# Vision transformer with re-attention, tree layer, and top-two mixture of experts

A Trainium2 kernel in raw Bass, and a series of changes to it. Each change is traced through the code, then its result is given.

`phase1` walks eight rounds of 288 tokens: `A_STEPS` embed the patches and run the first attention, and `B_STEPS` run the tree layer, the second attention, the shared expert and the routing. `rounds` issues round 0's A steps, then a `Fori` loop in which `MIXED` interleaves A of round i with B of round i - 1, then the last round's B steps. All engines follow this step order, each in its own stream, and within the steps only explicit semaphores order them; a `Signal` turns a round and an offset into the count to wait for. Results are spilled to `spill_h` and `spill_x` in DRAM by DMAs of the sync engine. `phase2` loads the spills, scatters rows to expert slots, runs the experts tile by tile over a ring of three buffers, gathers the results and stores the output.

## The inputs

The reference program's inputs, by name, type and shape:

~~~text
x: float32 [64, 3, 96, 96]
L0_tok_ln1_w: float32 [768]
L0_tok_W: float32 [256, 768]
L0_tok_ln2_w: float32 [256]
L0_attn_w_qkv: float32 [256, 3072]
L0_attn_reattn_w: float32 [16, 16]
L0_attn_ln_gamma: float32 [16]
L0_attn_ln_beta: float32 [16]
L0_attn_w_out: float32 [1024, 256]
L0_attn_b_out: float32 [256]
L0_ffn_W_in: float32 [2040, 256]
L0_ffn_b_in: float32 [2040]
L0_ffn_W_out: float32 [256, 2040]
L1_attn_w_in: float32 [768, 256]
L1_attn_b_in: float32 [768]
L1_attn_w_out: float32 [256, 256]
L1_attn_b_out: float32 [256]
L1_ffn_gate_w: float32 [256, 16]
L1_ffn_gate_b: float32 [16]
L1_ffn_w1: float32 [16, 256, 352]
L1_ffn_b1: float32 [16, 352]
L1_ffn_w3: float32 [16, 256, 352]
L1_ffn_b3: float32 [16, 352]
L1_ffn_w2: float32 [16, 352, 256]
L1_ffn_b2: float32 [16, 256]
L1_ffn_sw1: float32 [256, 704]
L1_ffn_sb1: float32 [704]
L1_ffn_sw3: float32 [256, 704]
L1_ffn_sb3: float32 [704]
L1_ffn_sw2: float32 [704, 256]
L1_ffn_sb2: float32 [256]
~~~

## The kernel

This version passes the check below. Parts that the changes do not touch are left out, as marked.

~~~python
from contextlib import ExitStack
import numpy as np
import concourse.bass as bass
from concourse import mybir
F32 = mybir.dt.float32
BF16 = mybir.dt.bfloat16
I32 = mybir.dt.int32
U32 = mybir.dt.uint32
ALU = mybir.AluOpType
ACT = mybir.ActivationFunctionType
X = mybir.AxisListType.X
B, L, D = 64, 36, 256
T = B * L
PD = 768
KP = PD // 128
IB = 8
NB = B // IB
TB = IB * L
TT = 96
NT = TB // TT
PAIRS = IB // 2
PT = 2 * L
SLOT = 64
SP2 = SLOT + L
DC = D // 128
H = 16
DH = 64
INNER = H * DH
QC = INNER // 128
IG = 8
NG = (L + IG - 1) // IG
LAST = L - (NG - 1) * IG
TREES, NODES = 8, 256
FC = TREES * 2
E_, INTER = 16, 352
SH = 704
SC = (SH + 127) // 128
IC = (INTER + 127) // 128
SLOTS = T * 2
TILES = (SLOTS + E_ * 127) // 128
GT = T // TT
SETUP = 27
# ... lines 43 to 48 left out
COLS, CW = layout([("ident", 128), ("ones", 128), ("pair", PT), ("own", 2), ("query", IG),
                   ("head4", 4), ("right", 2), ("below", TT), ("below16", E_), ("iota", E_),
                   ("half", 4), ("pos", NT * D), ("minushalf", L), ("starts", TILES)])
def constants():
    c = np.zeros((128, CW), np.float32)
    def put(name, a):
        at, w = COLS[name]
        c[:a.shape[0], at:at + w] = a
# ... lines 57 to 68 left out
    put("iota", np.tile(np.arange(E_), (128, 1)))
    put("minushalf", np.full((128, L), -0.5))
    put("starts", np.tile(128 * np.arange(TILES), (128, 1)))
# ... lines 72 to 86 left out
    put("pos", np.tile(pos, (IB, 1)).reshape(NT, TT, D).transpose(1, 0, 2).reshape(TT, NT * D))
    return c, toward
def program(nc, dram, out_dram):
    ctx = ExitStack()
    with ctx:
        def sb(name, shape, dt=F32):
            return ctx.enter_context(nc.sbuf_tensor(name, shape, dt))
        def semaphore(name):
            return ctx.enter_context(nc.semaphore(name))
        spill_h = nc.dram_tensor("spill_h", [T, D], F32, kind="Internal").ap()
        spill_x = nc.dram_tensor("spill_x", [T, D], F32, kind="Internal").ap()
        slot_x = nc.dram_tensor("slot_x", [TILES * 128, D], F32, kind="Internal").ap()
        slot_y = nc.dram_tensor("slot_y", [TILES * 128, D], F32, kind="Internal").ap()
        bank = [ctx.enter_context(nc.psum_tensor(f"bank{i}", [128, 512], F32)) for i in range(8)]
# ... lines 101 to 105 left out
        def C(name, parts=128):
            at, w = COLS[name]
            return const[0:parts, at:at + w]
        phase1(nc, dram, bank, oh, gate, rank, load, const, C, spill_h, spill_x, slot_x, semaphore)
        phase2(nc, dram, out_dram, bank, oh, gate, rank, load, const, C, spill_h, spill_x, slot_x, slot_y, semaphore)
def wait_apart(eng, sem, value, passed):
    eng.wait_ge(sem, value)
    eng.sem_inc(passed, 1)
class Signal:
    def __init__(self, sem, per, start=0):
        self.sem, self.per, self.start = sem, per, start
    def at(self, rnd, k):
        return rnd * self.per + (self.start + k)
def phase1(nc, dram, bank, oh, gate, rank, load, const, C, spill_h, spill_x, slot_x, semaphore):
    ctx = ExitStack()
    with ctx:
        def sb(name, shape, dt=F32):
            return ctx.enter_context(nc.sbuf_tensor(name, shape, dt))
        def sig(name, per=1, start=0):
            return Signal(semaphore(name), per, start)
        w_tok = sb("w_tok", [128, KP, D])
        w_qkv = sb("w_qkv", [128, DC, 3 * INNER])
        w_out0 = sb("w_out0", [128, QC, D])
        w_tree = sb("w_tree", [128, DC, TREES * NODES])
        w_leaf = sb("w_leaf", [128, FC, D])
        w_in1 = sb("w_in1", [128, DC, 3 * D])
        w_out1 = sb("w_out1", [128, DC, D])
# ... lines 133 to 141 left out
        b_out0 = sb("b_out0", [128, DC])
        b_tree = sb("b_tree", [128, FC])
        b_tree2 = sb("b_tree2", [128, FC])
        b_in1 = sb("b_in1", [128, 6])
        b_k1 = sb("b_k1", [128, DC, 4])
# ... lines 147 to 211 left out
        weights_in = semaphore("weights_in")
        pe_passed = semaphore("pe_passed")
        dve_passed = semaphore("dve_passed")
        pool_passed = semaphore("pool_passed")
        made = semaphore("made")
# ... lines 217 to 225 left out
        emb_stats = sig("emb_stats", 2 * NT)
        emb_rstd = sig("emb_rstd", 2)
        emb_steps = sig("emb_steps", 3 * NT)
        statsA = sig("statsA", 2 * NT)
        rstdA = sig("rstdA", 2)
        xA_ready = sig("xA_ready", NT)
        xH_ready = sig("xH_ready", NT)
        xA_turned = sig("xA_turned", 1)
        xTA_ready = sig("xTA_ready", 2)
        qk_done = sig("qk_done", 2 * QC)
        qk_ready = sig("qk_ready", 2 * QC)
        xsum_ready = sig("xsum_ready", 1)
        vsum_done = sig("vsum_done", 1)
# ... lines 239 to 254 left out
        out0_T = sig("out0_T", 2)
        out0_turned = sig("out0_turned", 1)
        hM_ready = sig("hM_ready", NT)
        statsH = sig("statsH", 2 * NT)
        rstdH = sig("rstdH", 2)
        hB_ready = sig("hB_ready", 3 * NT)
        statsB = sig("statsB", 2 * 2 * NT)
        rstdB = sig("rstdB", 2 * 2)
        xB_ready = sig("xB_ready", 2 * NT)
        xB_turned = sig("xB_turned", 3)
        xTB_ready = sig("xTB_ready", 2 * 3)
        projB = sig("projB", 2 * 3)
        projB_T = sig("projB_T", 2 * 3)
        projB_turned = sig("projB_turned", 3)
        z_done = sig("z_done", FC)
        z_tanh = sig("z_tanh", FC)
        z_half = sig("z_half", FC)
        z_silu = sig("z_silu", FC)
        decided = sig("decided", TREES)
        path_done = sig("path_done", FC)
        leaf_ready = sig("leaf_ready", FC)
        qkv1_done = sig("qkv1_done", 6)
        q1_ready = sig("q1_ready", 2)
# ... lines 278 to 287 left out
        sh_silu = sig("sh_silu", SC)
        sh_up = sig("sh_up", SC)
        lg_done = sig("lg_done", NT)
        rt_steps = sig("rt_steps", 14 * NT)
        rt_exp = sig("rt_exp", NT)
        rank_done = sig("rank_done", NT)
        spilled_h = sig("spilled_h", 16, 16)
        spilled_x = sig("spilled_x", 16, 16)
        zeroed = semaphore("zeroed")
        ranked = sig("ranked", 2 * NT)
        loads = [
            (const[:, :], dram["const"]), (w_tok[:, :, :], dram["w_tok"]), (w_qkv[:, :, :], dram["w_qkv"]),
            (w_out0[:, :, :], dram["w_out0"]), (w_tree[:, :, :], dram["w_tree"]), (w_leaf[:, :, :], dram["w_leaf"]),
            (w_in1[:, :, :], dram["w_in1"]), (w_out1[:, :, :], dram["w_out1"]), (w_sh1[:, :, :], dram["w_sh1"]),
# ... lines 302 to 310 left out
        WEIGHTS = 16 * len(loads)
        ident = C("ident")
        A_STEPS = (["patch", "turnp", "embed", "turne", "ln2", "xA", "qk0", "qk1", "qk2", "qk3", "vsum", "S0", "V0", "T0"]
                   + ["M0", "S1", "W0", "V1", "T1", "M1", "S2", "W1", "V2", "T2", "M2", "S3", "W2", "V3", "T3", "M3", "W3"]
                   + ["outP", "outT", "outN", "outX"])
        B_STEPS = ([f"z{c}" for c in range(FC + 1)] + ["leafP0", "leafP1", "leafT", "leafN", "leafX", "q1a", "q1b", "q1c"]
                   + ["s1_0", "r1_0", "s1_1", "r1_1", "s1_2", "r1_2", "s1_3", "r1_3", "o1P", "o1T", "o1N", "o1X"]
                   + [f"sh{c}" for c in range(SC)] + ["rt0", "rt1", "rt2", "shP", "shT", "shN"])
        MIXED = """patch turnp embed z0 z1 turne z2 z3 z4 ln2 z5 z6 z7 z8 xA z9 z10 qk0 z11 qk1 z12 qk2 z13 z14 qk3 z15 vsum
            z16 S0 V0 T0 leafP0 M0 S1 leafP1 leafT W0 V1 T1 leafN M1 S2 leafX q1a q1b q1c W1 V2 T2 s1_0 M2 S3 r1_0 s1_1
            W2 V3 T3 r1_1 s1_2 M3 r1_2 s1_3 W3 r1_3 outP o1P o1T outT o1N outN o1X sh0 sh1 sh2 sh3 sh4 sh5 rt0 rt1 rt2
            shP shT shN outX""".split()
        assert [s for s in MIXED if s in A_STEPS] == A_STEPS and [s for s in MIXED if s in B_STEPS] == B_STEPS
        def rounds(eng, steps):
            for s in A_STEPS:
                steps(s, 0)
            with eng.Fori(1, NB) as i:
                for s in MIXED:
                    steps(s, i if s in A_STEPS else i - 1)
            for s in B_STEPS:
                steps(s, NB - 1)
        block = ctx.enter_context(nc.Block())
        @block.sync
        def _(sp):
            sp.sem_inc(spilled_h.sem, 16)
            sp.sem_inc(spilled_x.sem, 16)
            for dst, src in loads:
                sp.dma_start(dst, src).then_inc(weights_in, 16)
            sp.wait_ge(made, 1)
            for t in range(TILES):
                sp.dma_start(slot_x[t * 128:(t + 1) * 128, :], zero).then_inc(zeroed, 16)
            def steps(s, r):
                if s == "patch":
                    sp.wait_ge(patch_turned.sem, patch_turned.at(r, 0))
                    sp.dma_start(patch[:, :, :], dram["patches"][bass.ds(r * TT, TT), :, :]).then_inc(patch_in.sem, 16)
                if s == "o1X":
                    sp.wait_ge(xB_ready.sem, xB_ready.at(r, 2 * NT))
                    sp.dma_start(spill_x[bass.ds(r * TB, TB), :].rearrange("(j p) d -> p j d", p=TT),
                                 xB[:, :, :]).then_inc(spilled_x.sem, 16)
                if s == "shN":
                    sp.wait_ge(hB_ready.sem, hB_ready.at(r, 3 * NT))
                    sp.dma_start(spill_h[bass.ds(r * TB, TB), :].rearrange("(j p) d -> p j d", p=TT),
                                 hout).then_inc(spilled_h.sem, 16)
            rounds(sp, steps)
            sp.wait_ge(spilled_h.sem, spilled_h.at(NB, 0))
            sp.wait_ge(spilled_x.sem, spilled_x.at(NB, 0))
            sp.wait_ge(zeroed, 16 * TILES)
        @block.gpsimd
        def _(pool):
            minus = C("minushalf")
            def inverse_root(out, mid, var_ap, done, r, k, eps):
                nc.gpsimd.tensor_scalar(mid, var_ap, 1.0, eps, ALU.mult, ALU.add).then_inc(done.sem, 1)
                pool.wait_ge(done.sem, done.at(r, k + 1))
                n = mid.shape[-1]
                nc.gpsimd.tensor_tensor(out, mid, minus[0:mid.shape[0], 0:n], ALU.pow).then_inc(done.sem, 1)
            pool.wait_ge(weights_in, WEIGHTS)
            def steps(s, r):
                if s == "patch":
                    wait_apart(pool, patch_stats.sem, patch_stats.at(r, 3 * NT), pool_passed)
                    inverse_root(rsA[:, 1, :], rsA[:, 0, :], mvA[:, :, 1], patch_rstd, r, 0, 1e-5)
                if s == "ln2":
                    wait_apart(pool, emb_stats.sem, emb_stats.at(r, 2 * NT), pool_passed)
                    inverse_root(rsA[:, 1, :], rsA[:, 0, :], mvA[:, :, 1], emb_rstd, r, 0, 1e-5)
                if s == "ln2":
                    wait_apart(pool, statsA.sem, statsA.at(r, 2 * NT), pool_passed)
                    inverse_root(rsA[:, 1, :], rsA[:, 0, :], mvA[:, :, 1], rstdA, r, 0, 1e-5)
                if s[0] == "M":
                    p = int(s[1:])
                    wait_apart(pool, mixvar.sem, mixvar.at(r, p + 1), pool_passed)
                    nc.gpsimd.tensor_scalar(var[:, 1, :], var[:, 0, :], 1.0 / H, 1e-3,
                                            ALU.mult, ALU.add).then_inc(mix_rstd.sem, 1)
                    pool.wait_ge(mix_rstd.sem, mix_rstd.at(r, 3 * p + 1))
                    nc.gpsimd.tensor_tensor(var[:, 2, :], var[:, 1, :], minus[0:PT, 0:L], ALU.pow).then_inc(mix_rstd.sem, 1)
                    pool.wait_ge(mix_rstd.sem, mix_rstd.at(r, 3 * p + 2))
                    nc.gpsimd.tensor_tensor(own[:, :, :], var[:, 2, :].unsqueeze(1).to_broadcast([PT, 2, L]),
                                            C("own", PT).unsqueeze(2).to_broadcast([PT, 2, L]),
                                            ALU.mult).then_inc(mix_rstd.sem, 1)
                for g, name in enumerate(["outN", "leafN", "o1N"]):
                    if s == name:
                        st, rs, mv, done, k = (statsH, rsH, mvH, rstdH, 0) if g == 0 else (statsB, rsB, mvB, rstdB, g - 1)
                        wait_apart(pool, st.sem, st.at(r, 2 * NT * (k + 1)), pool_passed)
                        inverse_root(rs[:, 1, :], rs[:, 0, :], mv[:, :, 1], done, r, 2 * k, 1e-5)
            rounds(pool, steps)
        @block.scalar
        def _(act):
            def copy(dst, src, sem, **kw):
                nc.scalar.activation(dst, src, ACT.Identity, **kw).then_inc(sem.sem, 1)
            act.wait_ge(weights_in, WEIGHTS)
            act.wait_ge(made, SETUP)
            def turn_in(xT, turned, ready, r, k):
                act.wait_ge(turned.sem, turned.at(r, k + 1))
                for m in range(DC):
                    copy(xT[:, m, :], bank[(0 if xT is xTA else 5) + m][:, 0:TB], ready)
# ... lines 404 to 410 left out
            def steps(s, r):
# ... lines 412 to 447 left out
                if s[0] == "z" and s != f"z{FC}":
# ... lines 449 to 452 left out
                    copy(zb[:, c % 2, :], bank[5 + c % 2][:, 0:TB], z_half, scale=0.5, bias=b_tree2[:, c:c + 1])
                    act.wait_ge(z_half.sem, z_half.at(r, c + 1))
                    nc.scalar.activation(th[:, c % 2, :], zb[:, c % 2, :], ACT.Tanh).then_inc(z_tanh.sem, 1)
                if s == "leafP1":
                    glueB(r, 0, None)
# ... lines 458 to 481 left out
                if s[:2] == "sh" and s[2:].isdigit():
# ... lines 483 to 487 left out
                    else:
                        act.wait_ge(leaf_ready.sem, leaf_ready.at(r, FC))
                    copy(zb[0:n, c % 2, :], bank[5][0:n, 0:TB], sh_half, scale=0.5, bias=b_sh12[0:n, c:c + 1])
                    act.wait_ge(sh_half.sem, sh_half.at(r, c + 1))
                    nc.scalar.activation(th[0:n, c % 2, :], zb[0:n, c % 2, :], ACT.Tanh).then_inc(sh_tanh.sem, 1)
                if s[:2] == "rt":
                    j = int(s[2:])
# ... lines 495 to 500 left out
        def _(pe):
            def project(dst, weight, x, cols, chunks, sig_, rows=None):
                for k in range(chunks):
                    n = 128 if rows is None else min(128, rows - 128 * k)
                    last = nc.tensor.matmul(dst, weight[0:n, k, cols], x[0:n, k, :], start=k == 0, stop=k == chunks - 1)
                last.then_inc(sig_.sem, 1)
            def turn_out(yT, b0, turned):
                for j in range(NT):
                    for m in range(DC):
                        last = nc.tensor.transpose(bank[b0 + j // 2][0:TT, (j % 2) * D + m * 128:(j % 2) * D + (m + 1) * 128],
                                                   yT[:, m, j * TT:(j + 1) * TT], ident)
                last.then_inc(turned.sem, 1)
            def turn_back(x, b0, turned):
                for j in range(NT):
                    for m in range(DC):
                        last = nc.tensor.transpose(bank[b0 + m][:, j * TT:(j + 1) * TT],
                                                   x[:, j, m * 128:(m + 1) * 128], ident[0:TT, 0:TT])
                last.then_inc(turned.sem, 1)
            pe.wait_ge(weights_in, WEIGHTS)
            pe.wait_ge(made, SETUP)
            def outB(r, g):
                pe.wait_ge(projB_T.sem, projB_T.at(r, 2 * g + 2))
                turn_out(yTB, 5, projB_turned)
            def backB(r, g):
                pe.wait_ge(xB_ready.sem, xB_ready.at(r, NT * (g + 1)))
                turn_back(xB, 5, xB_turned)
            def path(r, c):
                pe.wait_ge(decided.sem, decided.at(r, c // 2 + 1))
                if c:
                    pe.wait_ge(leaf_ready.sem, leaf_ready.at(r, c))
                nc.tensor.matmul(bank[7][:, 0:TB], toward[:, (c % 2) * 128:(c % 2 + 1) * 128], dec[:, :],
                                 start=True, stop=True).then_inc(path_done.sem, 1)
            def steps(s, r):
# ... lines 534 to 599 left out
                if s[0] == "M":
                    pe.wait_ge(v_ready.sem, v_ready.at(r, 2 * p + 2))
                    pe.wait_ge(sm_steps.sem, sm_steps.at(r, 5 * p + 5))
                    for c in range(NG):
                        w = IG if c < NG - 1 else LAST
                        dst = bank[3][0:PT, c * 128:(c + 1) * 128] if c < NG - 1 else bank[4][0:PT, 0:H * w]
                        mat = mix8[0:H * w, 0:w, :].rearrange("p i g -> p (i g)")
                        last = nc.tensor.matmul(dst, prob[0:H * w, c, :], mat, start=True, stop=True)
                    last.then_inc(mixed.sem, 1)
                if s[0] == "W":
# ... lines 610 to 621 left out
                if s == "outT":
                    pe.wait_ge(out0_T.sem, out0_T.at(r, 2))
                    turn_out(yTA, 0, out0_turned)
                if s == "outX":
                    if not isinstance(r, int):
                        pe.wait_ge(hB_ready.sem, hB_ready.at(r - 1, 3 * NT))
                    pe.wait_ge(xH_ready.sem, xH_ready.at(r, NT))
                    turn_back(xA, 5, xB_turned)
                if s[0] == "z" and s != f"z{FC}":
                    c = int(s[1:])
                    if c == 0:
                        pe.wait_ge(xTB_ready.sem, xTB_ready.at(r, 2))
                    if c >= 2:
                        pe.wait_ge(z_half.sem, z_half.at(r, c - 1))
                    project(bank[5 + c % 2][:, 0:TB], w_tree, xTB, slice(c * 128, (c + 1) * 128), DC, z_done)
                    if c:
                        path(r, c - 1)
                if s == f"z{FC}":
                    path(r, FC - 1)
                if s == "leafP0":
                    pe.wait_ge(leaf_ready.sem, leaf_ready.at(r, FC))
                    project(bank[5][:, 0:TB], w_leaf, big, slice(0, 128), FC, projB)
                if s == "leafP1":
                    project(bank[6][:, 0:TB], w_leaf, big, slice(128, 256), FC, projB)
                if s == "leafT":
                    outB(r, 0)
                if s == "leafX":
                    backB(r, 0)
                if s == "q1a":
                    pe.wait_ge(xTB_ready.sem, xTB_ready.at(r, 4))
                if s[:2] == "q1":
                    for c in {"a": (0, 1), "b": (2, 3), "c": (4, 5)}[s[2]]:
                        if c in (2, 3):
                            pe.wait_ge(q1_ready.sem, q1_ready.at(r, c - 1))
# ... lines 656 to 683 left out
                    pe.wait_ge(o1_ready.sem, o1_ready.at(r, PAIRS))
                    for m in range(DC):
                        project(bank[5 + m][:, 0:TB], w_out1, o1, slice(m * 128, (m + 1) * 128), DC, projB)
                if s == "o1T":
                    outB(r, 1)
                if s == "o1X":
                    backB(r, 1)
                if s[:2] == "sh" and s[2:].isdigit():
                    c = int(s[2:])
                    n = min(128, SH - 128 * c)
                    if c:
                        pe.wait_ge(sh_half.sem, sh_half.at(r, c))
                    else:
# ... lines 697 to 721 left out
        def _(dve):
# ... lines 723 to 734 left out
            for k in range(KP):
                step(v.tensor_scalar(w_tok[:, k, :], w_tok[:, k, :], g_ln1[:, k:k + 1], None, ALU.mult))
            step(v.tensor_reduce(wm[:, 0:1], wx[:, :], X, ALU.add, negate=True))
            step(v.tensor_scalar(wm[:, 1:2], wm[:, 0:1], 1.0 / H, None, ALU.mult))
            step(v.tensor_scalar(wx[:, :], wx[:, :], wm[:, 1:2], None, ALU.add))
            step(v.tensor_tensor(mix8[:, :, :], wx[:, :].unsqueeze(1).to_broadcast([128, IG, H]),
                                 C("query").unsqueeze(2).to_broadcast([128, IG, H]), ALU.mult))
            step(v.tensor_scalar(b_tree2[:, :], b_tree[:, :], 0.5, None, ALU.mult))
            step(v.tensor_scalar(b_sh12[:, :], b_sh1[:, :], 0.5, None, ALU.mult))
            for c in range(DC):
                step(v.tensor_scalar(b_k1[:, c, :], C("head4"), b_in1[:, 2 + c:3 + c], None, ALU.mult))
            step(v.tensor_scalar(b_q1[:, :], b_in1[:, 0:2], 0.25, None, ALU.mult))
            step(v.tensor_copy(toward[:, :], toward32))
            assert n[0] == SETUP, n[0]
            def stats(src, st, mv, j, sig_, r, k):
                v.bn_stats(st, src).then_inc(sig_.sem, 1)
                wait_apart(dve, sig_.sem, sig_.at(r, k + 1), dve_passed)
                v.bn_aggr(mv[:, j, :], st).then_inc(sig_.sem, 1)
            def norm(dst, src, mv, rs, j, sig_):
                v.tensor_scalar(dst, src, mv[:, j, 0:1], rs[:, 1, j:j + 1], ALU.subtract, ALU.mult).then_inc(sig_.sem, 1)
            def add(r, k, dst, old, base, turned, tk, sem):
                dve.wait_ge(turned.sem, turned.at(r, tk))
                for j in range(NT):
                    v.tensor_tensor(dst[:, j, :], bank[base + j // 2][0:TT, (j % 2) * D:(j % 2 + 1) * D],
                                    old[:, j, :], ALU.add).then_inc(sem.sem, 1)
            def normed(r, k, x, x_ready, src, ready, st, mv, rs, stats_, rstd):
                for j in range(NT):
                    dve.wait_ge(ready.sem, ready.at(r, NT * k + j + 1))
                    stats(src[:, j, :], st[:, j, :], mv, j, stats_, r, 2 * (NT * k + j))
                dve.wait_ge(stats_.sem, stats_.at(r, 2 * NT * (k + 1)))
                dve.wait_ge(rstd.sem, rstd.at(r, 2 * (k + 1)))
                for j in range(NT):
                    norm(x[:, j, :], src[:, j, :], mv, rs, j, x_ready)
            def steps(s, r):
                if s == "patch":
                    dve.wait_ge(patch_in.sem, patch_in.at(r, 16))
                    for j in range(NT):
                        for e in range(2):
                            v.bn_stats(stA[:, j, 6 * e:6 * e + 6], patch[:, j, 384 * e:384 * e + 384]).then_inc(patch_stats.sem, 1)
# ... lines 774 to 777 left out
                    for j in range(NT):
                        norm(patch[:, j, :], patch[:, j, :], mvA, rsA, j, patch_norm)
                if s == "ln2":
                    dve.wait_ge(emb_turned.sem, emb_turned.at(r, 1))
                    dve.wait_ge(patch_norm.sem, patch_norm.at(r, NT))
                    for j in range(NT):
                        src = bank[j // 2][0:TT, (j % 2) * D:(j % 2 + 1) * D]
                        stats(src, stA[:, j, 0:6], mvA, j, emb_stats, r, 2 * j)
                    dve.wait_ge(emb_stats.sem, emb_stats.at(r, 2 * NT))
                    dve.wait_ge(emb_rstd.sem, emb_rstd.at(r, 2))
# ... lines 788 to 790 left out
                    for j in range(NT):
                        dve.wait_ge(emb_steps.sem, emb_steps.at(r, j + 1))
                        v.tensor_tensor(hA[:, j, :], hA[:, j, :], g_ln2[:, :], ALU.mult).then_inc(emb_steps.sem, 1)
                    for j in range(NT):
                        dve.wait_ge(emb_steps.sem, emb_steps.at(r, NT + j + 1))
                        v.tensor_tensor(hA[:, j, :], hA[:, j, :], pos[:, j, :], ALU.add).then_inc(emb_steps.sem, 1)
                    for j in range(NT):
                        dve.wait_ge(emb_steps.sem, emb_steps.at(r, 2 * NT + j + 1))
# ... lines 799 to 836 left out
                if s[0] == "M":
# ... lines 838 to 840 left out
                    for part, (i0, i1) in enumerate(((0, 32), (32, L))):
                        n = i1 - i0
                        src = bank[3 + part][0:PT, 0:n * H].rearrange("q (i g) -> q g i", g=H)
                        v.tensor_tensor(att[:, :, :, i0:i1], src.unsqueeze(2).to_broadcast([PT, H, 2, n]),
                                        own[:, :, i0:i1].unsqueeze(1).to_broadcast([PT, H, 2, n]),
                                        ALU.mult).then_inc(att_ready.sem, 1)
                if s[0] == "W":
                    for half in range(2):
                        dve.wait_ge(av_done.sem, av_done.at(r, 2 * p + half + 1))
                        bias = vbias[:, 4 * half:4 * half + 4, 2 * p:2 * p + 2].unsqueeze(3).to_broadcast([128, 4, 2, L])
                        v.tensor_tensor(wide[:, 4 * half:4 * half + 4, p * PT:(p + 1) * PT].rearrange("q c (m l) -> q c m l", m=2),
                                        bank[3 + half][:, 0:4 * PT].rearrange("q (c m l) -> q c m l", c=4, m=2),
                                        bias, ALU.add).then_inc(av_ready.sem, 1)
                if s == "outN":
                    add(r, 0, hM, hA, 0, out0_turned, 1, hM_ready)
                    normed(r, 0, xA, xH_ready, hM, hM_ready, stH, mvH, rsH, statsH, rstdH)
                if s[0] == "z":
                    c = int(s[1:])
                    if c:
                        e = c - 1
                        dve.wait_ge(z_silu.sem, z_silu.at(r, e + 1))
                        dve.wait_ge(path_done.sem, path_done.at(r, e + 1))
                        if c == 9:
                            dve.wait_ge(spilled_h.sem, spilled_h.at(r, 0))
                        rights = C("right")[:, e % 2:e % 2 + 1]
                        v.scalar_tensor_tensor(big[:, e, :], bank[7][:, 0:TB], rights, zb[:, e % 2, :],
                                               ALU.is_equal, ALU.mult).then_inc(leaf_ready.sem, 1)
                    if c < FC and c % 2 == 0:
                        dve.wait_ge(z_half.sem, z_half.at(r, c + 1))
                        v.tensor_scalar(dec[:, :], zb[:, c % 2, :], 0.0, None, ALU.is_gt).then_inc(decided.sem, 1)
                    if c < FC:
                        dve.wait_ge(z_half.sem, z_half.at(r, c + 1))
                        dve.wait_ge(z_tanh.sem, z_tanh.at(r, c + 1))
                        if c % 2 == 0:
                            dve.wait_ge(decided.sem, decided.at(r, c // 2 + 1))
                        v.scalar_tensor_tensor(zb[:, c % 2, :], th[:, c % 2, :], 1.0, zb[:, c % 2, :],
                                               ALU.add, ALU.mult).then_inc(z_silu.sem, 1)
                if s == "leafN":
                    add(r, 0, hB, hM, 5, projB_turned, 1, hB_ready)
                    dve.wait_ge(spilled_x.sem, spilled_x.at(r, 0))
                    normed(r, 0, xB, xB_ready, hB, hB_ready, stB, mvB, rsB, statsB, rstdB)
                if s[:2] == "s1":
                    p = int(s[3:])
                    dve.wait_ge(sc1_done.sem, sc1_done.at(r, p + 1))
                    for b in range(2):
                        src = bank[5 + b][0:SP2, 0:8 * L].rearrange("q (h l) -> q h l", l=L)
                        v.tensor_reduce(m1[:, 0, 8 * b:8 * b + 8], src, X, ALU.max).then_inc(sm1_steps.sem, 1)
                    dve.wait_ge(sm1_steps.sem, sm1_steps.at(r, 8 * p + 2))
                    for b in range(2):
                        src = bank[5 + b][0:SP2, 0:8 * L].rearrange("q (h l) -> q h l", l=L)
                        v.tensor_tensor(e1[:, 8 * b:8 * b + 8, :], src,
                                        m1[:, 0, 8 * b:8 * b + 8].unsqueeze(2).to_broadcast([SP2, 8, L]),
                                        ALU.subtract).then_inc(sm1_steps.sem, 1)
                if s[:2] == "r1":
# ... lines 895 to 900 left out
                    for b in range(2):
                        bb = slice(8 * b, 8 * b + 8)
                        dst = r1[:, :, :].rearrange("q (c b a) d -> q b c a d", c=2, b=2)[:, b]
                        v.tensor_tensor(dst, m1[:, 1, bb].rearrange("q (c a) -> q c a", c=2).unsqueeze(3).to_broadcast([SP2, 2, 4, 16]),
                                        m1[:, 2, bb].rearrange("q (c a) -> q c a", c=2).unsqueeze(3).to_broadcast([SP2, 2, 4, 16]),
                                        ALU.mult).then_inc(sm1_steps.sem, 1)
                    dve.wait_ge(r1_turned.sem, r1_turned.at(r, p + 1))
                    dve.wait_ge(v1_ready.sem, v1_ready.at(r, 2))
                    tok = slice(p * PT, (p + 1) * PT)
                    v.tensor_tensor(o1[:, :, tok], v1[:, :, tok], bank[7][:, 0:2 * PT].rearrange("q (c t) -> q c t", c=DC),
                                    ALU.mult).then_inc(o1_ready.sem, 1)
                if s == "o1N":
                    add(r, 1, hB, hB, 5, projB_turned, 2, hB_ready)
                    normed(r, 1, xB, xB_ready, hB, hB_ready, stB, mvB, rsB, statsB, rstdB)
                if s[:2] == "sh" and s[2:].isdigit():
                    c = int(s[2:])
                    nn = min(128, SH - 128 * c)
                    dve.wait_ge(sh_half.sem, sh_half.at(r, c + 1))
                    dve.wait_ge(sh_tanh.sem, sh_tanh.at(r, c + 1))
                    v.scalar_tensor_tensor(zb[0:nn, c % 2, :], th[0:nn, c % 2, :], 1.0, zb[0:nn, c % 2, :],
                                           ALU.add, ALU.mult).then_inc(sh_silu.sem, 1)
                    dve.wait_ge(sh_silu.sem, sh_silu.at(r, c + 1))
                    dve.wait_ge(sh_done.sem, sh_done.at(r, 2 * c + 2))
                    if c == SC - 1:
                        dve.wait_ge(zeroed, 16 * TILES)
                    v.scalar_tensor_tensor(up[0:nn, c, :], bank[6][0:nn, 0:TB], b_sh3[0:nn, c:c + 1], zb[0:nn, c % 2, :],
                                           ALU.add, ALU.mult).then_inc(sh_up.sem, 1)
                if s[:2] == "rt":
                    route(r, int(s[2:]))
                if s == "shN":
                    add(r, 2, hout, hB, 5, projB_turned, 3, hB_ready)
            def two_images(full):
                return bass.AP(full.tensor, full.offset, [list(full.ap[0]), list(full.ap[1]), [SLOT, 2], [1, L]])
            def route(r, j):
                k = 14 * j
                at = [0]
                def do(ins):
                    at[0] += 1
                    ins.then_inc(rt_steps.sem, 1)
                def own_wait():
                    dve.wait_ge(rt_steps.sem, rt_steps.at(r, k + at[0]))
                g = r * NT + j
                dve.wait_ge(lg_done.sem, lg_done.at(r, j + 1))
                do(v.tensor_tensor(lg[:, 0, :], bank[7][0:TT, 0:E_], b_gate[:, :], ALU.add))
                wait_apart(dve, rt_steps.sem, rt_steps.at(r, k + at[0]), dve_passed)
                do(v.max(top[:, :], lg[:, 0, :]))
                own_wait()
                do(v.tensor_scalar(lg[:, 1, :], lg[:, 0, :], top[:, 0:1], None, ALU.subtract))
                do(v.max_index(topi[:, :], top[:, :], lg[:, 0, :]))
                own_wait()
                do(v.tensor_copy(topf[:, :], topi[:, 0:2]))
                own_wait()
                for e in range(2):
                    do(v.tensor_scalar(oh[:, e, bass.ds(g, 1), :].rearrange("q a e -> q (a e)"), C("iota", TT), topf[:, e:e + 1], None, ALU.is_equal))
                dve.wait_ge(rt_exp.sem, rt_exp.at(r, j + 1))
                do(v.tensor_reduce(gsum[:, 0:1], lg[:, 1, :], X, ALU.add))
                own_wait()
                do(v.tensor_tensor(both[:, :], oh[:, 0, bass.ds(g, 1), :].rearrange("q a e -> q (a e)"),
                                   oh[:, 1, bass.ds(g, 1), :].rearrange("q a e -> q (a e)"), ALU.add))
                assert at[0] == 9
                do(v.reciprocal(gsum[:, 1:2], gsum[:, 0:1]))
                own_wait()
                do(v.tensor_tensor(rk[:, :, :], oh[:, :, bass.ds(g, 1), :].rearrange("q b a e -> q b (a e)"),
                                   lg[:, 1, :].unsqueeze(1).to_broadcast([TT, 2, E_]), ALU.mult))
                own_wait()
                do(v.tensor_reduce(gsum[:, 2:4], rk[:, :, :], X, ALU.add))
                own_wait()
                do(v.tensor_scalar(gate[:, bass.ds(g, 1), :].rearrange("q a b -> q (a b)"), gsum[:, 2:4], gsum[:, 1:2], None, ALU.mult))
                dve.wait_ge(rank_done.sem, rank_done.at(r, j + 1))
                do(v.tensor_tensor(rk[:, :, :], oh[:, :, bass.ds(g, 1), :].rearrange("q b a e -> q b (a e)"),
                                   bank[7][0:TT, 64:64 + E_].unsqueeze(1).to_broadcast([TT, 2, E_]), ALU.mult))
                own_wait()
                assert at[0] == 14
                v.tensor_reduce(rank[:, :, bass.ds(g, 1)].rearrange("q b a -> q (b a)"), rk[:, :, :], X,
                                ALU.add).then_inc(ranked.sem, 1)
                v.tensor_tensor(load[:, :], load[:, :], both[:, :], ALU.add).then_inc(ranked.sem, 1)
                dve.wait_ge(ranked.sem, ranked.at(r, 2 * j + 2))
            rounds(dve, steps)
def phase2(nc, dram, out_dram, bank, oh, gate, rank, load, const, C, spill_h, spill_x, slot_x, slot_y, semaphore):
    ctx = ExitStack()
    with ctx:
        def sb(name, shape, dt=F32):
            return ctx.enter_context(nc.sbuf_tensor(name, shape, dt))
        RING = 3
        WE = 4 * INTER + 2 * D + 2 * IC
# ... lines 986 to 1007 left out
        h_in = semaphore("h_in")
        x_in = semaphore("x_in")
        counted = semaphore("counted")
        placed = semaphore("placed")
        offsets = semaphore("offsets")
        scattered = semaphore("scattered")
        w_in = [semaphore(f"w_in{i}") for i in range(RING)]
        xg_in = [semaphore(f"xg_in{i}") for i in range(RING)]
        xg_turned = semaphore("xg_turned")
        xgT_ready = semaphore("xgT_ready")
        up_done = semaphore("up_done")
        half_done = semaphore("half_done")
        tanh_done = semaphore("tanh_done")
        silu_done = semaphore("silu_done")
        a_ready = semaphore("a_ready")
        y_done = semaphore("y_done")
        y_ready = semaphore("y_ready")
        y_out = [semaphore(f"y_out{i}") for i in range(RING)]
        gathered = [semaphore(f"gathered{i}") for i in range(GT // 4)]
        added = semaphore("added")
        stored = semaphore("stored")
        PLACED = 13
# ... lines 1030 to 1055 left out
        def _(sp):
            sp.dma_start(x[:, :, :], spill_x.rearrange("(g p) d -> p g d", p=TT)).then_inc(x_in, 16)
            sp.dma_start(h[:, :, :], spill_h.rearrange("(g p) d -> p g d", p=TT)).then_inc(h_in, 16)
            sp.wait_ge(placed, PLACED)
            sp.wait_ge(scattered, 16 * 2 * GT)
            def tile(rnd, k):
                t = rnd * RING + k
                if not isinstance(rnd, int) or rnd:
                    sp.wait_ge(y_ready, t - RING + 1)
                e = sp.value_load(owneri[0:1, bass.ds(t, 1)], min_val=0, max_val=E_ - 1)
                sp.dma_start(xg[:, k, :], slot_x[bass.ds(t * 128, 128), :]).then_inc(xg_in[k], 16)
                sp.dma_start(we[:, k, :], dram["we"][bass.ds(e, 1), :, :].rearrange("a p n -> (a p) n")).then_inc(w_in[k], 16)
                sp.dma_start(w2b[:, k, :], dram["w2b"][bass.ds(e, 1), :, :].rearrange("a p n -> (a p) n")).then_inc(w_in[k], 16)
                sp.dma_start(b2[:, k, :], dram["b2"][bass.ds(e, 1), :].to_broadcast([128, D])).then_inc(w_in[k], 16)
            tiles(tile)(sp)
            for g in range(GT):
                sp.wait_ge(added, 2 * g + 2)
                sp.dma_start(out_dram[g * TT:(g + 1) * TT, :], h[:, g, :]).then_inc(stored, 16)
            sp.wait_ge(stored, 16 * GT)
        @block.gpsimd
        def _(pool):
            pool.wait_ge(x_in, 16)
            pool.wait_ge(placed, PLACED)
            for e in range(2):
                for g in range(GT):
                    nc.gpsimd.indirect_dma_start(
                        out=slot_x, out_offset=bass.IndirectOffsetOnAxis(ap=pos[:, e * GT + g:e * GT + g + 1], axis=0),
                        in_=x[:, g, :], in_offset=None).then_inc(scattered, 16)
            for k in range(RING):
                pool.wait_ge(y_out[k], 16 * (TILES // RING))
            for g in range(GT):
                for e in range(2):
                    nc.gpsimd.indirect_dma_start(
                        out=back[:, e * GT + g, :], out_offset=None, in_=slot_y,
                        in_offset=bass.IndirectOffsetOnAxis(ap=pos[:, e * GT + g:e * GT + g + 1], axis=0),
                    ).then_inc(gathered[g // 4], 16)
        @block.tensor
        def _(pe):
            nc.tensor.matmul(bank[0][0:E_, 0:128], load[:, :], C("ones", TT), start=True, stop=True).then_inc(counted, 1)
            pe.wait_ge(placed, 3)
            nc.tensor.matmul(bank[1][0:TT, 0:E_], padded[:, 0:TT], C("below16", E_), start=True, stop=True).then_inc(offsets, 1)
            pe.wait_ge(placed, PLACED)
            def turn(rnd, k):
                pe.wait_ge(xg_in[k], (rnd + 1) * 16)
                for m in range(DC):
                    last = nc.tensor.transpose(turned[:, m * 128:(m + 1) * 128], xg[:, k, m * 128:(m + 1) * 128], ident)
                last.then_inc(xg_turned, 1)
            def down(rnd, k):
                t = rnd * RING + k
                pe.wait_ge(a_ready, t * IC + IC)
                if not isinstance(rnd, int) or t:
                    pe.wait_ge(y_ready, t)
                for c in range(IC):
                    n = min(128, INTER - 128 * c)
                    last = nc.tensor.matmul(y_bank, ax[0:n, k, c, :], w2[k][:, c, :] if c < 2 else w2b[:, k, :],
                                            start=c == 0, stop=c == IC - 1)
                last.then_inc(y_done, 1)
            def tile(rnd, k):
                t = rnd * RING + k
                pe.wait_ge(xgT_ready, t + 1)
                pe.wait_ge(w_in[k], (rnd + 1) * 48)
                for e, w in enumerate((w1[k], w3[k])):
                    for c in range(IC):
                        n = min(128, INTER - 128 * c)
                        for m in range(DC):
                            last = nc.tensor.matmul(bank[2 + 2 * k + e][0:n, c * 128:(c + 1) * 128],
                                                    w[:, m, c * 128:c * 128 + n], xgT[:, k, m, :],
                                                    start=m == 0, stop=m == DC - 1)
                    last.then_inc(up_done, 1)
                if before(rnd, k):
                    down(*before(rnd, k))
                if after(rnd, k):
                    turn(*after(rnd, k))
            turn(0, 0)
            tiles(tile)(pe)
            down(TILES // RING - 1, RING - 1)
        @block.scalar
        def _(act):
            def rows(rnd, k):
                t = rnd * RING + k
                act.wait_ge(xg_turned, t + 1)
                nc.scalar.activation(xgT[:, k, :, :].rearrange("p c t -> p (c t)"), turned, ACT.Identity).then_inc(xgT_ready, 1)
            def store(rnd, k):
                t = rnd * RING + k
                act.wait_ge(y_ready, t + 1)
                act.dma_start(slot_y[bass.ds(t * 128, 128), :], yx[:, k, :]).then_inc(y_out[k], 16)
            def tile(rnd, k):
                t = rnd * RING + k
                act.wait_ge(half_done, t * IC + IC)
                nc.scalar.activation(thx[:, k, :, :], zx[:, k, :, :], ACT.Tanh).then_inc(tanh_done, 1)
                if after(rnd, k):
                    rows(*after(rnd, k))
                if before(rnd, k):
                    store(*before(rnd, k))
            rows(0, 0)
            tiles(tile)(act)
            store(TILES // RING - 1, RING - 1)
# ... lines 1153 to 1212 left out
def kernel(**inputs):
# ... lines 1214 to 1216 left out
    def rows(w):
        return w.reshape(-1, 128, w.shape[1]).transpose(1, 0, 2)
# ... lines 1219 to 1241 left out
    arrays = {
# ... lines 1243 to 1247 left out
        "wx": np.tile(a["L0_attn_reattn_w"], (IG, 1)),
# ... lines 1249 to 1258 left out
    for name, x in arrays.items():
        x = np.ascontiguousarray(x)
        feed[f"in_{name}"] = x
        dram[name] = nc.dram_tensor(f"in_{name}", x.shape, mybir.dt.from_np(x.dtype), kind="ExternalInput").ap()
    out = nc.dram_tensor("out", (T, D), F32, kind="ExternalOutput").ap()
# ... lines 1264 to 1267 left out
~~~

## The check

Each version is built for the chip and then run in the instruction-level simulator with its race detector on. The run must end, and the outputs must be finite and agree with the reference within bounds. A version can fail by a data race (a PSUM bank conflict among them), a semaphore race, a deadlock, NaN or inf, wrong values, a read of memory that it has not written, or a refusal by the build. The simulator fills memory that was never written with NaN and refuses most reads of bytes that still belong to an earlier tile.

## Change 1, to the kernel above

This one passes the check and is taken as given; a later change starts from it.

~~~diff
--- before.py
+++ after.py
@@ -121,8 +121,8 @@
     with ctx:
         def sb(name, shape, dt=F32):
             return ctx.enter_context(nc.sbuf_tensor(name, shape, dt))
-        def sig(name, per=1, start=0):
-            return Signal(semaphore(name), per, start)
+        def sig(name, per=1):
+            return Signal(semaphore(name), per)
         w_tok = sb("w_tok", [128, KP, D])
         w_qkv = sb("w_qkv", [128, DC, 3 * INNER])
         w_out0 = sb("w_out0", [128, QC, D])
@@ -291,8 +291,8 @@
         rt_steps = sig("rt_steps", 14 * NT)
         rt_exp = sig("rt_exp", NT)
         rank_done = sig("rank_done", NT)
-        spilled_h = sig("spilled_h", 16, 16)
-        spilled_x = sig("spilled_x", 16, 16)
+        spilled_h = sig("spilled_h", 16)
+        spilled_x = sig("spilled_x", 16)
         zeroed = semaphore("zeroed")
         ranked = sig("ranked", 2 * NT)
         loads = [
@@ -332,8 +332,6 @@
         block = ctx.enter_context(nc.Block())
         @block.sync
         def _(sp):
-            sp.sem_inc(spilled_h.sem, 16)
-            sp.sem_inc(spilled_x.sem, 16)
             for dst, src in loads:
                 sp.dma_start(dst, src).then_inc(weights_in, 16)
             sp.wait_ge(made, 1)
@@ -352,8 +350,8 @@
                     sp.dma_start(spill_h[bass.ds(r * TB, TB), :].rearrange("(j p) d -> p j d", p=TT),
                                  hout).then_inc(spilled_h.sem, 16)
             rounds(sp, steps)
-            sp.wait_ge(spilled_h.sem, spilled_h.at(NB, 0))
-            sp.wait_ge(spilled_x.sem, spilled_x.at(NB, 0))
+            sp.wait_ge(spilled_h.sem, 16 * NB)
+            sp.wait_ge(spilled_x.sem, 16 * NB)
             sp.wait_ge(zeroed, 16 * TILES)
         @block.gpsimd
         def _(pool):
~~~

## Change 2, to the kernel above

This one passes the check and is taken as given; a later change starts from it.

~~~diff
--- before.py
+++ after.py
@@ -752,7 +752,7 @@
                 v.bn_aggr(mv[:, j, :], st).then_inc(sig_.sem, 1)
             def norm(dst, src, mv, rs, j, sig_):
                 v.tensor_scalar(dst, src, mv[:, j, 0:1], rs[:, 1, j:j + 1], ALU.subtract, ALU.mult).then_inc(sig_.sem, 1)
-            def add(r, k, dst, old, base, turned, tk, sem):
+            def add(r, dst, old, base, turned, tk, sem):
                 dve.wait_ge(turned.sem, turned.at(r, tk))
                 for j in range(NT):
                     v.tensor_tensor(dst[:, j, :], bank[base + j // 2][0:TT, (j % 2) * D:(j % 2 + 1) * D],
@@ -852,7 +852,7 @@
                                         bank[3 + half][:, 0:4 * PT].rearrange("q (c m l) -> q c m l", c=4, m=2),
                                         bias, ALU.add).then_inc(av_ready.sem, 1)
                 if s == "outN":
-                    add(r, 0, hM, hA, 0, out0_turned, 1, hM_ready)
+                    add(r, hM, hA, 0, out0_turned, 1, hM_ready)
                     normed(r, 0, xA, xH_ready, hM, hM_ready, stH, mvH, rsH, statsH, rstdH)
                 if s[0] == "z":
                     c = int(s[1:])
@@ -876,7 +876,7 @@
                         v.scalar_tensor_tensor(zb[:, c % 2, :], th[:, c % 2, :], 1.0, zb[:, c % 2, :],
                                                ALU.add, ALU.mult).then_inc(z_silu.sem, 1)
                 if s == "leafN":
-                    add(r, 0, hB, hM, 5, projB_turned, 1, hB_ready)
+                    add(r, hB, hM, 5, projB_turned, 1, hB_ready)
                     dve.wait_ge(spilled_x.sem, spilled_x.at(r, 0))
                     normed(r, 0, xB, xB_ready, hB, hB_ready, stB, mvB, rsB, statsB, rstdB)
                 if s[:2] == "s1":
@@ -910,7 +910,7 @@
                     v.tensor_tensor(o1[:, :, tok], v1[:, :, tok], bank[7][:, 0:2 * PT].rearrange("q (c t) -> q c t", c=DC),
                                     ALU.mult).then_inc(o1_ready.sem, 1)
                 if s == "o1N":
-                    add(r, 1, hB, hB, 5, projB_turned, 2, hB_ready)
+                    add(r, hB, hB, 5, projB_turned, 2, hB_ready)
                     normed(r, 1, xB, xB_ready, hB, hB_ready, stB, mvB, rsB, statsB, rstdB)
                 if s[:2] == "sh" and s[2:].isdigit():
                     c = int(s[2:])
@@ -928,7 +928,7 @@
                 if s[:2] == "rt":
                     route(r, int(s[2:]))
                 if s == "shN":
-                    add(r, 2, hout, hB, 5, projB_turned, 3, hB_ready)
+                    add(r, hout, hB, 5, projB_turned, 3, hB_ready)
             def two_images(full):
                 return bass.AP(full.tensor, full.offset, [list(full.ap[0]), list(full.ap[1]), [SLOT, 2], [1, L]])
             def route(r, j):
~~~

## Change 3, on top of change 1

This one passes the check and is taken as given; some later changes start from it.

~~~diff
--- before.py
+++ after.py
@@ -112,10 +112,10 @@
     eng.wait_ge(sem, value)
     eng.sem_inc(passed, 1)
 class Signal:
-    def __init__(self, sem, per, start=0):
-        self.sem, self.per, self.start = sem, per, start
+    def __init__(self, sem, per):
+        self.sem, self.per = sem, per
     def at(self, rnd, k):
-        return rnd * self.per + (self.start + k)
+        return rnd * self.per + k
 def phase1(nc, dram, bank, oh, gate, rank, load, const, C, spill_h, spill_x, slot_x, semaphore):
     ctx = ExitStack()
     with ctx:
@@ -350,8 +350,8 @@
                     sp.dma_start(spill_h[bass.ds(r * TB, TB), :].rearrange("(j p) d -> p j d", p=TT),
                                  hout).then_inc(spilled_h.sem, 16)
             rounds(sp, steps)
-            sp.wait_ge(spilled_h.sem, 16 * NB)
-            sp.wait_ge(spilled_x.sem, 16 * NB)
+            sp.wait_ge(spilled_h.sem, spilled_h.at(NB, 0))
+            sp.wait_ge(spilled_x.sem, spilled_x.at(NB, 0))
             sp.wait_ge(zeroed, 16 * TILES)
         @block.gpsimd
         def _(pool):
~~~

## Change 4, on top of change 2

~~~diff
--- before.py
+++ after.py
@@ -352,8 +352,8 @@
                     sp.dma_start(spill_h[bass.ds(r * TB, TB), :].rearrange("(j p) d -> p j d", p=TT),
                                  hout).then_inc(spilled_h.sem, 16)
             rounds(sp, steps)
-            sp.wait_ge(spilled_h.sem, spilled_h.at(NB, 0))
-            sp.wait_ge(spilled_x.sem, spilled_x.at(NB, 0))
+            sp.wait_ge(spilled_h.sem, 16 * NB)
+            sp.wait_ge(spilled_x.sem, 16 * NB)
             sp.wait_ge(zeroed, 16 * TILES)
         @block.gpsimd
         def _(pool):
~~~

This change writes the sync engine's final waits on `spilled_h` and `spilled_x` as `16 * NB` in place of `at(NB, 0)`. Two things are to be checked: whether the waits on `at(r, 0)` in `z9` and `leafN` still match the counts that the semaphores carry, and whether `16 * NB` is reached only after the last spill has landed, before `phase2` reads `spill_h` and `spill_x`.

Both signals are built with a start of 16, so `at(r, 0)` is 16r + 16. The sync engine opens with `sp.sem_inc(spilled_h.sem, 16)` and the same for `spilled_x`, and each spill adds 16, so r finished spills leave 16 + 16r. The waits in `z9` and `leafN` of round r stand ahead of that round's own spill and therefore need all r earlier ones. They still match.

Eight spills bring each semaphore to 16 + 128 = 144. The new value `16 * NB` is 128, which is 16 + 7 * 16: it is reached when rounds 0 to 6 have landed. Round 7's `o1X` spill writes rows 2016 to 2303 of `spill_x` and is not covered; the wait on `zeroed` counts only the fills of `slot_x`.

The sync engine's first act in `phase2` is a DMA that reads all of `spill_x`, with no further wait. The Trainium skill's page "DMA: Bandwidth & Descriptors" says that sharing a queue does not make an earlier write visible to a later read. The last 288 rows are read unordered. `spill_h` falls short equally, but its load comes second.

Verdict: it fails with a data race.

Result: the version failed with a data race.

~~~text
RaceCondition: Single-core race (core 0)
READ(spill_x) without proper synchronization with prior op WRITE(spill_x) that updates spilled_x to 144, but this READ only waited on spilled_x >= 128. Both are SDMA packets (numbered per (queue, engine) ring, over the whole run, in the order their producers registered them): prior is packets on HWDGE queue of SP (qSPDynamicHW) engines 0,1,2,3,4,5,6,7,8,9,10,11,12,13,14,15 (#99 on engine 0); current is packets on HWDGE queue of SP (qSPDynamicHW) engines 0,1,2,3,4,5,6,7,8,9,10,11,12,13,14,15 (#101 on engine 0): same ring (engine 0), but no packet from #99 up to (not including) #101 carries DMB, [cut]
[cut]
~~~

## Change 5, on top of change 3

~~~diff
--- before.py
+++ after.py
@@ -332,6 +332,8 @@
         block = ctx.enter_context(nc.Block())
         @block.sync
         def _(sp):
+            sp.sem_inc(spilled_h.sem, 16)
+            sp.sem_inc(spilled_x.sem, 16)
             for dst, src in loads:
                 sp.dma_start(dst, src).then_inc(weights_in, 16)
             sp.wait_ge(made, 1)
@@ -350,8 +352,8 @@
                     sp.dma_start(spill_h[bass.ds(r * TB, TB), :].rearrange("(j p) d -> p j d", p=TT),
                                  hout).then_inc(spilled_h.sem, 16)
             rounds(sp, steps)
-            sp.wait_ge(spilled_h.sem, spilled_h.at(NB, 0))
-            sp.wait_ge(spilled_x.sem, spilled_x.at(NB, 0))
+            sp.wait_ge(spilled_h.sem, 16 * NB)
+            sp.wait_ge(spilled_x.sem, 16 * NB)
             sp.wait_ge(zeroed, 16 * TILES)
         @block.gpsimd
         def _(pool):
~~~

This change adds an initial `sem_inc` of 16 on `spilled_h` and `spilled_x` and writes the final waits as `16 * NB`. Two things are to be checked: whether `spilled_h.at(r, 0)` and `spilled_x.at(r, 0)` are reached only after the previous round's spills have read their source buffers, and whether `16 * NB` is reached only after the last spills have landed in `spill_h` and `spill_x`.

`Signal` has no start, so `at(r, 0)` is 16r, while the semaphores now begin at 16. After r spills they hold 16 + 16r, so from round 1 on each wait passes one spill early. `z9` waits on `spilled_h` just before it writes `big[:, 8, :]`; the place of that wait implies that, from that chunk on, `big` is the storage that the `shN` spill reads as `hout`.

Inside the loop the `patch` DMA follows the previous iteration's spill on the same queue, and the vector engine waits for `patch_in` before `z9`. The tail's `B_STEPS` have no `patch`. Round 7 waits for 112 = 16 + 6 * 16, reached with rounds 0 to 5. Round 6's spill, which takes the count to 128, can still be reading when `big[:, 8, :]` is overwritten.

The final `16 * NB` is 128 = 16 + 7 * 16, so round 7's spills are uncovered too, and `leafN` of round 7 has the same shortfall on `xB`. Both stand behind the tail's `z9`, so the write of `big` breaks first.

Verdict: it fails with a data race.

Result: the version failed with a data race.

~~~text
RaceCondition: Single-core race (core 0)
WRITE(big) without proper synchronization with prior op READ(big) that updates spilled_h to 128, but this WRITE only waited on spilled_h >= 112. The prior op is SDMA packets on HWDGE queue of SP (qSPDynamicHW) engines 0,1,2,3,4,5,6,7,8,9,10,11,12,13,14,15 (#98 on engine 0).
Prior Instruction I-168 :  SP DMACopy wait:S[hB_ready]>=R[SP_tmp_165] out=[dt.float32@spill_h_set:R[SP_tmp_160][[256, 96], [24576, 3], [1, 256]], R64[SP_bcreg1_lo:SP_bcreg1_hi]] in=[dt.float32@big_set+2304:[[5760, 96], [256, 3], [1, 256]], R64[SP_bcreg1_lo:SP_bcreg1_hi]] queue=qSPDynamicHW mode=Copy oob_is_err=True cce_op=AluOpType.bypass single_packet=False ant_dge_precooked=True  update:S[spilled_h]+=16
[cut]
~~~

## Change 6, on top of change 3

~~~diff
--- before.py
+++ after.py
@@ -229,7 +229,6 @@
         statsA = sig("statsA", 2 * NT)
         rstdA = sig("rstdA", 2)
         xA_ready = sig("xA_ready", NT)
-        xH_ready = sig("xH_ready", NT)
         xA_turned = sig("xA_turned", 1)
         xTA_ready = sig("xTA_ready", 2)
         qk_done = sig("qk_done", 2 * QC)
@@ -260,7 +259,7 @@
         hB_ready = sig("hB_ready", 3 * NT)
         statsB = sig("statsB", 2 * 2 * NT)
         rstdB = sig("rstdB", 2 * 2)
-        xB_ready = sig("xB_ready", 2 * NT)
+        xB_ready = sig("xB_ready", 3 * NT)
         xB_turned = sig("xB_turned", 3)
         xTB_ready = sig("xTB_ready", 2 * 3)
         projB = sig("projB", 2 * 3)
@@ -342,7 +341,7 @@
                     sp.wait_ge(patch_turned.sem, patch_turned.at(r, 0))
                     sp.dma_start(patch[:, :, :], dram["patches"][bass.ds(r * TT, TT), :, :]).then_inc(patch_in.sem, 16)
                 if s == "o1X":
-                    sp.wait_ge(xB_ready.sem, xB_ready.at(r, 2 * NT))
+                    sp.wait_ge(xB_ready.sem, xB_ready.at(r, 3 * NT))
                     sp.dma_start(spill_x[bass.ds(r * TB, TB), :].rearrange("(j p) d -> p j d", p=TT),
                                  xB[:, :, :]).then_inc(spilled_x.sem, 16)
                 if s == "shN":
@@ -350,8 +349,8 @@
                     sp.dma_start(spill_h[bass.ds(r * TB, TB), :].rearrange("(j p) d -> p j d", p=TT),
                                  hout).then_inc(spilled_h.sem, 16)
             rounds(sp, steps)
-            sp.wait_ge(spilled_h.sem, spilled_h.at(NB, 0))
-            sp.wait_ge(spilled_x.sem, spilled_x.at(NB, 0))
+            sp.wait_ge(spilled_h.sem, 16 * NB)
+            sp.wait_ge(spilled_x.sem, 16 * NB)
             sp.wait_ge(zeroed, 16 * TILES)
         @block.gpsimd
         def _(pool):
@@ -623,8 +622,7 @@
                 if s == "outX":
                     if not isinstance(r, int):
                         pe.wait_ge(hB_ready.sem, hB_ready.at(r - 1, 3 * NT))
-                    pe.wait_ge(xH_ready.sem, xH_ready.at(r, NT))
-                    turn_back(xA, 5, xB_turned)
+                    backB(r, 0)
                 if s[0] == "z" and s != f"z{FC}":
                     c = int(s[1:])
                     if c == 0:
@@ -644,7 +642,7 @@
                 if s == "leafT":
                     outB(r, 0)
                 if s == "leafX":
-                    backB(r, 0)
+                    backB(r, 1)
                 if s == "q1a":
                     pe.wait_ge(xTB_ready.sem, xTB_ready.at(r, 4))
                 if s[:2] == "q1":
@@ -685,7 +683,7 @@
                 if s == "o1T":
                     outB(r, 1)
                 if s == "o1X":
-                    backB(r, 1)
+                    backB(r, 2)
                 if s[:2] == "sh" and s[2:].isdigit():
                     c = int(s[2:])
                     n = min(128, SH - 128 * c)
@@ -755,14 +753,14 @@
                 for j in range(NT):
                     v.tensor_tensor(dst[:, j, :], bank[base + j // 2][0:TT, (j % 2) * D:(j % 2 + 1) * D],
                                     old[:, j, :], ALU.add).then_inc(sem.sem, 1)
-            def normed(r, k, x, x_ready, src, ready, st, mv, rs, stats_, rstd):
+            def normed(r, k, src, ready, st, mv, rs, stats_, rstd):
                 for j in range(NT):
                     dve.wait_ge(ready.sem, ready.at(r, NT * k + j + 1))
                     stats(src[:, j, :], st[:, j, :], mv, j, stats_, r, 2 * (NT * k + j))
                 dve.wait_ge(stats_.sem, stats_.at(r, 2 * NT * (k + 1)))
                 dve.wait_ge(rstd.sem, rstd.at(r, 2 * (k + 1)))
                 for j in range(NT):
-                    norm(x[:, j, :], src[:, j, :], mv, rs, j, x_ready)
+                    norm(xB[:, j, :], src[:, j, :], mv, rs, j, xB_ready)
             def steps(s, r):
                 if s == "patch":
                     dve.wait_ge(patch_in.sem, patch_in.at(r, 16))
@@ -851,9 +849,13 @@
                                         bias, ALU.add).then_inc(av_ready.sem, 1)
                 if s == "outN":
                     add(r, 0, hM, hA, 0, out0_turned, 1, hM_ready)
-                    normed(r, 0, xA, xH_ready, hM, hM_ready, stH, mvH, rsH, statsH, rstdH)
+                    dve.wait_ge(spilled_x.sem, spilled_x.at(r, 0))
+                    normed(r, 0, hM, hM_ready, stH, mvH, rsH, statsH, rstdH)
                 if s[0] == "z":
                     c = int(s[1:])
+                    if c < FC and c % 2 == 0:
+                        dve.wait_ge(z_half.sem, z_half.at(r, c + 1))
+                        v.tensor_scalar(dec[:, :], zb[:, c % 2, :], 0.0, None, ALU.is_gt).then_inc(decided.sem, 1)
                     if c:
                         e = c - 1
                         dve.wait_ge(z_silu.sem, z_silu.at(r, e + 1))
@@ -863,9 +865,6 @@
                         rights = C("right")[:, e % 2:e % 2 + 1]
                         v.scalar_tensor_tensor(big[:, e, :], bank[7][:, 0:TB], rights, zb[:, e % 2, :],
                                                ALU.is_equal, ALU.mult).then_inc(leaf_ready.sem, 1)
-                    if c < FC and c % 2 == 0:
-                        dve.wait_ge(z_half.sem, z_half.at(r, c + 1))
-                        v.tensor_scalar(dec[:, :], zb[:, c % 2, :], 0.0, None, ALU.is_gt).then_inc(decided.sem, 1)
                     if c < FC:
                         dve.wait_ge(z_half.sem, z_half.at(r, c + 1))
                         dve.wait_ge(z_tanh.sem, z_tanh.at(r, c + 1))
@@ -875,8 +874,7 @@
                                                ALU.add, ALU.mult).then_inc(z_silu.sem, 1)
                 if s == "leafN":
                     add(r, 0, hB, hM, 5, projB_turned, 1, hB_ready)
-                    dve.wait_ge(spilled_x.sem, spilled_x.at(r, 0))
-                    normed(r, 0, xB, xB_ready, hB, hB_ready, stB, mvB, rsB, statsB, rstdB)
+                    normed(r, 0, hB, hB_ready, stB, mvB, rsB, statsB, rstdB)
                 if s[:2] == "s1":
                     p = int(s[3:])
                     dve.wait_ge(sc1_done.sem, sc1_done.at(r, p + 1))
@@ -909,7 +907,7 @@
                                     ALU.mult).then_inc(o1_ready.sem, 1)
                 if s == "o1N":
                     add(r, 1, hB, hB, 5, projB_turned, 2, hB_ready)
-                    normed(r, 1, xB, xB_ready, hB, hB_ready, stB, mvB, rsB, statsB, rstdB)
+                    normed(r, 1, hB, hB_ready, stB, mvB, rsB, statsB, rstdB)
                 if s[:2] == "sh" and s[2:].isdigit():
                     c = int(s[2:])
                     nn = min(128, SH - 128 * c)
~~~

This change makes `outN` normalize into `xB` under `xB_ready` instead of `xA` under `xH_ready`, moves the `spilled_x` wait there, and writes `dec` ahead of the `leaf_ready` work in each `z` step that has both. Two things are to be checked: whether `path` has finished reading `dec` before it is overwritten, and whether `backB(r, 2)` has read `xB` before the next round's `outN` overwrites it.

In iteration i = 1 the B steps belong to round 0. `path(r, 1)` reads `dec` for the odd half of tree 0; the tensor engine issues it in `z2`, after `project` of chunk 2 into `bank[5]`. It needs `decided` at 1 and `leaf_ready` at 1, both given before the vector engine enters `z2`.

In `z2` the vector engine now writes `dec` for tree 1 first. Its only wait in `z2` ahead of that write is `z_half.at(r, 3)`, raised by the scalar engine's copy of chunk 2 out of `bank[5]`. That copy uses `project`'s output, which precedes `path(r, 1)` in the tensor engine's stream, so it proves nothing about that matmul. The vector engine has so far waited for `path_done` at 1; the wait for 2, which covers `path(r, 1)`, now stands behind the write. `dec` can change under its reader.

For `xB`, `MIXED` places `outN` before `o1X`, and `outN` waits for `out0_turned` and `spilled_x`, neither raised by the tensor engine's `o1X`. So `backB(0, 2)` is unordered against round 1's `outN` as well. That second fault comes later: `z2` stands far ahead of `outN` in the same iteration.

Verdict: it fails with a data race.

Result: the version failed with a data race.

~~~text
RaceCondition: Single-core race (core 0)
WRITE(dec) without proper synchronization with prior op READ(dec) which is PE instruction #410, but this WRITE is only synchronized with PE instructions through #409.
Prior Instruction I-1554 :  PE Matmult wait:S[leaf_ready]>=R[PE_tmp_1547] out=[dt.float32@bank7_set:[[512, 128], [1, 288]]] in=[dt.bfloat16@dec_set:[[288, 128], [1, 288]], dt.bfloat16@toward_set+128:[[256, 128], [1, 128]]] start_tensor_calc=True stop_tensor_calc=True tile_size=(128, 128) tile_position=(0, 0)  update:S[path_done]++1
[cut]
~~~

## Change 7, on top of change 3

~~~diff
--- before.py
+++ after.py
@@ -229,7 +229,6 @@
         statsA = sig("statsA", 2 * NT)
         rstdA = sig("rstdA", 2)
         xA_ready = sig("xA_ready", NT)
-        xH_ready = sig("xH_ready", NT)
         xA_turned = sig("xA_turned", 1)
         xTA_ready = sig("xTA_ready", 2)
         qk_done = sig("qk_done", 2 * QC)
@@ -260,7 +259,7 @@
         hB_ready = sig("hB_ready", 3 * NT)
         statsB = sig("statsB", 2 * 2 * NT)
         rstdB = sig("rstdB", 2 * 2)
-        xB_ready = sig("xB_ready", 2 * NT)
+        xB_ready = sig("xB_ready", 3 * NT)
         xB_turned = sig("xB_turned", 3)
         xTB_ready = sig("xTB_ready", 2 * 3)
         projB = sig("projB", 2 * 3)
@@ -342,7 +341,7 @@
                     sp.wait_ge(patch_turned.sem, patch_turned.at(r, 0))
                     sp.dma_start(patch[:, :, :], dram["patches"][bass.ds(r * TT, TT), :, :]).then_inc(patch_in.sem, 16)
                 if s == "o1X":
-                    sp.wait_ge(xB_ready.sem, xB_ready.at(r, 2 * NT))
+                    sp.wait_ge(xB_ready.sem, xB_ready.at(r, 3 * NT))
                     sp.dma_start(spill_x[bass.ds(r * TB, TB), :].rearrange("(j p) d -> p j d", p=TT),
                                  xB[:, :, :]).then_inc(spilled_x.sem, 16)
                 if s == "shN":
@@ -350,8 +349,8 @@
                     sp.dma_start(spill_h[bass.ds(r * TB, TB), :].rearrange("(j p) d -> p j d", p=TT),
                                  hout).then_inc(spilled_h.sem, 16)
             rounds(sp, steps)
-            sp.wait_ge(spilled_h.sem, spilled_h.at(NB, 0))
-            sp.wait_ge(spilled_x.sem, spilled_x.at(NB, 0))
+            sp.wait_ge(spilled_h.sem, 16 * NB)
+            sp.wait_ge(spilled_x.sem, 16 * NB)
             sp.wait_ge(zeroed, 16 * TILES)
         @block.gpsimd
         def _(pool):
@@ -623,8 +622,7 @@
                 if s == "outX":
                     if not isinstance(r, int):
                         pe.wait_ge(hB_ready.sem, hB_ready.at(r - 1, 3 * NT))
-                    pe.wait_ge(xH_ready.sem, xH_ready.at(r, NT))
-                    turn_back(xA, 5, xB_turned)
+                    backB(r, 0)
                 if s[0] == "z" and s != f"z{FC}":
                     c = int(s[1:])
                     if c == 0:
@@ -644,7 +642,7 @@
                 if s == "leafT":
                     outB(r, 0)
                 if s == "leafX":
-                    backB(r, 0)
+                    backB(r, 1)
                 if s == "q1a":
                     pe.wait_ge(xTB_ready.sem, xTB_ready.at(r, 4))
                 if s[:2] == "q1":
@@ -685,7 +683,7 @@
                 if s == "o1T":
                     outB(r, 1)
                 if s == "o1X":
-                    backB(r, 1)
+                    backB(r, 2)
                 if s[:2] == "sh" and s[2:].isdigit():
                     c = int(s[2:])
                     n = min(128, SH - 128 * c)
@@ -755,14 +753,14 @@
                 for j in range(NT):
                     v.tensor_tensor(dst[:, j, :], bank[base + j // 2][0:TT, (j % 2) * D:(j % 2 + 1) * D],
                                     old[:, j, :], ALU.add).then_inc(sem.sem, 1)
-            def normed(r, k, x, x_ready, src, ready, st, mv, rs, stats_, rstd):
+            def normed(r, k, src, ready, st, mv, rs, stats_, rstd):
                 for j in range(NT):
                     dve.wait_ge(ready.sem, ready.at(r, NT * k + j + 1))
                     stats(src[:, j, :], st[:, j, :], mv, j, stats_, r, 2 * (NT * k + j))
                 dve.wait_ge(stats_.sem, stats_.at(r, 2 * NT * (k + 1)))
                 dve.wait_ge(rstd.sem, rstd.at(r, 2 * (k + 1)))
                 for j in range(NT):
-                    norm(x[:, j, :], src[:, j, :], mv, rs, j, x_ready)
+                    norm(xB[:, j, :], src[:, j, :], mv, rs, j, xB_ready)
             def steps(s, r):
                 if s == "patch":
                     dve.wait_ge(patch_in.sem, patch_in.at(r, 16))
@@ -851,7 +849,8 @@
                                         bias, ALU.add).then_inc(av_ready.sem, 1)
                 if s == "outN":
                     add(r, 0, hM, hA, 0, out0_turned, 1, hM_ready)
-                    normed(r, 0, xA, xH_ready, hM, hM_ready, stH, mvH, rsH, statsH, rstdH)
+                    dve.wait_ge(spilled_x.sem, spilled_x.at(r, 0))
+                    normed(r, 0, hM, hM_ready, stH, mvH, rsH, statsH, rstdH)
                 if s[0] == "z":
                     c = int(s[1:])
                     if c:
@@ -875,8 +874,7 @@
                                                ALU.add, ALU.mult).then_inc(z_silu.sem, 1)
                 if s == "leafN":
                     add(r, 0, hB, hM, 5, projB_turned, 1, hB_ready)
-                    dve.wait_ge(spilled_x.sem, spilled_x.at(r, 0))
-                    normed(r, 0, xB, xB_ready, hB, hB_ready, stB, mvB, rsB, statsB, rstdB)
+                    normed(r, 0, hB, hB_ready, stB, mvB, rsB, statsB, rstdB)
                 if s[:2] == "s1":
                     p = int(s[3:])
                     dve.wait_ge(sc1_done.sem, sc1_done.at(r, p + 1))
@@ -909,7 +907,7 @@
                                     ALU.mult).then_inc(o1_ready.sem, 1)
                 if s == "o1N":
                     add(r, 1, hB, hB, 5, projB_turned, 2, hB_ready)
-                    normed(r, 1, xB, xB_ready, hB, hB_ready, stB, mvB, rsB, statsB, rstdB)
+                    normed(r, 1, hB, hB_ready, stB, mvB, rsB, statsB, rstdB)
                 if s[:2] == "sh" and s[2:].isdigit():
                     c = int(s[2:])
                     nn = min(128, SH - 128 * c)
~~~

This change makes `outN` normalize into `xB` under `xB_ready` instead of `xA` under `xH_ready`, and moves the `spilled_x` wait from `leafN` to `outN`. Two things are to be checked: whether the counts of `xB_ready` reach `outX`, `leafX` and `o1X` in the order their waits assume, and whether `backB(r, 2)` has read `xB` before the next round's `outN` overwrites it.

`xB_ready` now gains nine per round, three each from `outN`, `leafN` and `o1N`. The vector engine issues round 0's `outN` before the loop; iteration i = 1 then issues round 0's `leafN`, round 0's `o1N` and round 1's `outN`. The count passes 3, 6, 9 and 12. `backB(0, 0)` waits for 3, `backB(0, 1)` for 6, `backB(0, 2)` and the sync engine's spill for 9, and `backB(1, 0)` for 12. The counts arrive in the order that the waits assume.

`MIXED` runs `outT o1N outN o1X`. After `o1N` has filled `xB` for round 0, the vector engine goes straight to round 1's `outN`. There it waits for `out0_turned`, raised by the tensor engine's `outT`; for `spilled_x` at 16, which shows that round 0's spill has finished with `xB`; and for its own statistics and the Pool engine's `rstdH`.

None of these comes from the tensor engine's `o1X`, which stands behind `outT` in its stream. `backB(0, 2)` can still have `xB` to read when the first `norm` of `outN` overwrites `xB[:, 0, :]` with round 1's rows.

Verdict: it fails with a data race.

Result: the version failed with a data race.

~~~text
RaceCondition: Single-core race (core 0)
WRITE(xB) without proper synchronization with prior op READ(xB) which is PE instruction #977, but this WRITE is only synchronized with PE instructions through #976.
Prior Instruction I-2373 :  PE Matmult wait:S[xB_ready]>=R[PE_tmp_2370] out=[dt.float32@bank5_set:[[512, 128], [1, 96]]] in=[dt.float32@const_set:[[1331, 96], [1, 96]], dt.float32@xB_set:[[768, 96], [1, 128]]] start_tensor_calc=True stop_tensor_calc=True is_transpose=True tile_size=(128, 128) tile_position=(0, 0) 
[cut]
~~~
